# A change to a kernel

A Trainium2 kernel in Tile for eight cores. Each change is traced through the code before it is run; then its result is given, and at the end why.

## The inputs

From the reference program:

~~~python
kernel_name = 'mk_adj_ffn_d1_adj_r2_b4f3a0'
_drawn_inputs = setup_float32
def setup_float32(seed: int=0):
    np.random.seed(seed)
    _w = jnp.asarray
    def _rec_inputs():
        import jax
        import jax.numpy as jnp
        _gk = jax.random.key(0)
        x = -0.0002928 + 1 * jax.random.normal(jax.random.fold_in(_gk, 1), (3327, 256), jnp.float32)
        _a = jax.random.bernoulli(jax.random.fold_in(_gk, 2), 0.00480914, (3327, 3327))
        _af = _a.astype(jnp.float32)
        adj = _af
        return (x, adj)
    x, adj = _rec_inputs()
    def _L0_gnn_setup():
        import jax, jax.numpy as jnp
        import numpy as np
        N = 4096
        D_IN = 256
        HEADS = 8
        DPH = 256 // HEADS
        EDGE_P = 0.01
        key = jax.random.key(0)
        k1, k2, k3 = jax.random.split(key, 3)
        H = jax.random.normal(k1, (N, D_IN), dtype=jnp.float32)
        adj = (jax.random.uniform(k2, (N, N)) < EDGE_P).astype(jnp.float32)
        limit = float(np.sqrt(6.0 / (D_IN + DPH)))
        W = jax.random.uniform(k3, (HEADS, D_IN, DPH), jnp.float32, -limit, limit)
        b = jnp.zeros((HEADS, DPH), jnp.float32)
        return {'H': H, 'adj': adj, 'W': W, 'b': b}
    _L0_gnn_all = _L0_gnn_setup()
    _L0_gnn_in = {k: v for k, v in _L0_gnn_all.items() if k in ('W', 'b')}
    del _L0_gnn_all
    def _L0_ffn_setup():
        import jax, jax.numpy as jnp
        import numpy as np
        B, S, D, H, E = (4, 512, 256, 1024, 8)
        key = jax.random.key(0)
        ks = jax.random.split(key, 7)
        scale = 1.0 / np.sqrt(D)
        return {'x': jax.random.normal(ks[0], (B, S, D), dtype=jnp.float32), 'Wg': jax.random.normal(ks[1], (D, E), dtype=jnp.float32) * scale, 'bg': jnp.zeros((E,), dtype=jnp.float32), 'W1': jax.random.normal(ks[2], (E, D, H), dtype=jnp.float32) * scale, 'b1': jnp.zeros((E, H), dtype=jnp.float32), 'W2': jax.random.normal(ks[3], (E, H, D), dtype=jnp.float32) * (1.0 / np.sqrt(H)), 'b2': jnp.zeros((E, D), dtype=jnp.float32)}
    _L0_ffn_all = _L0_ffn_setup()
    _L0_ffn_in = {k: v for k, v in _L0_ffn_all.items() if k in ('Wg', 'bg', 'W1', 'b1', 'W2', 'b2')}
    del _L0_ffn_all
    return {'x': x, 'adj': adj, 'L0_gnn_W': _L0_gnn_in['W'], 'L0_gnn_b': _L0_gnn_in['b'], 'L0_ffn_Wg': _L0_ffn_in['Wg'], 'L0_ffn_bg': _L0_ffn_in['bg'], 'L0_ffn_W1': _L0_ffn_in['W1'], 'L0_ffn_b1': _L0_ffn_in['b1'], 'L0_ffn_W2': _L0_ffn_in['W2'], 'L0_ffn_b2': _L0_ffn_in['b2']}
def setup_float32(seed=0):
    import zlib
    import numpy as np
    out = dict(_drawn_inputs(seed))
    spreads = {'L0_gnn_b': (0.0, 0.403),
     'L0_ffn_bg': (0.0, 0.721),
     'L0_ffn_b1': (0.0, 0.8),
     'L0_ffn_b2': (0.0, 0.8)}
    factors = {}
    for name, (base, spread) in spreads.items():
        noise = np.random.default_rng([zlib.crc32(name.encode()), seed]).standard_normal(out[name].shape)
        drawn = base * np.exp(spread * noise) if base else spread * noise
        out[name] = jnp.asarray(drawn.astype(out[name].dtype))
    for name, factor in factors.items():
        out[name] = (out[name] * factor).astype(out[name].dtype)
    return out
def setup_inputs():
    return {k: jnp.asarray(v).astype(jnp.bfloat16) for k, v in setup_float32(0).items()}
~~~

## The kernel

This version passes the check below. Parts that the changes do not touch are left out, as marked.

~~~python
import numpy as np
import ml_dtypes
import concourse.bass as bass
import concourse.tile as tile
from concourse import mybir
from concourse.libnrt import PhysicalAddress, get_dma_mask_from_physical, logical_to_physical_core_id
F32, BF16, F16, I32 = mybir.dt.float32, mybir.dt.bfloat16, mybir.dt.float16, mybir.dt.int32
ALU = mybir.AluOpType
ACTF = mybir.ActivationFunctionType
AX = mybir.AxisListType
ET = mybir.EngineType
N, D, E, H = 3327, 256, 8, 1024
TP, NT = 104, 4
R = TP * NT
NC = 26
GROUPS = [(c, min(c + 4, NC)) for c in range(0, NC, 4)]
CAP = 64
NOV = 6
EARLY = 5
NJ = 2 * NOV
NQ = 7
NL = E // 2 + NOV
SLOTS = NQ * 2 * CAP
FAR = 4096.0
CODE = 512
EPS = 1e-5
def row_start(r):
    return r * (N - R) // 7
def input_shard_spec():
    return {}
def _consts():
    c = np.zeros((128, 128 + TP + 128 + 128 + TP), np.float32)
    c[:, :128] = np.eye(128)
    k, m = np.meshgrid(np.arange(TP), np.arange(TP), indexing="ij")
    c[:TP, 128:128 + TP] = (k < m)
    c[:, 128 + TP:256 + TP] = 1.0
    c[:, 256 + TP:384 + TP] = 1.0 / D
    c[:, 384 + TP:] = np.eye(128)[:, :TP]
    c[TP, 384 + TP:] = 1.0
    w8 = np.tile(8.0 - np.arange(E), NT)
    late = np.arange(E) >= EARLY
    jr = (np.arange(NJ)[:, None] - NOV * late[None, :]).reshape(-1)
    thr = np.tile(np.arange(1, NOV + 1) * CAP, E)
    ex = (np.arange(E)[None, :] - EARLY * (np.arange(NJ) >= NOV)[:, None]).reshape(-1)
    k64 = CODE * np.arange(E) - 2048 - (FAR + CAP * (E - 1)) - CAP * NOV * late
    f = np.concatenate([w8, jr, thr, ex, np.arange(E) != EARLY, k64])
    f = np.broadcast_to(f, (128, f.size))
    f = np.concatenate([f, np.arange(128)[:, None] + 128 * np.arange(NL)[None, :]], axis=1)
    return c.astype(ml_dtypes.bfloat16), np.ascontiguousarray(f.astype(np.float32))
def kernel(tc, ins, outs):
    nc = tc.nc
    V, S, G, PE = nc.vector, nc.scalar, nc.gpsimd, nc.tensor
    out = outs[0]
    x, adj = ins["x"], ins["adj"]
    cb, cf = _consts()
    cb_d = nc.inline_tensor(cb, name="cb")
    cf_d = nc.inline_tensor(cf, name="cf")
    with (
        tc.sbuf_pool(name="const", bufs=1) as cp,
        tc.sbuf_pool(name="big", bufs=1) as bp,
        tc.sbuf_pool(name="work", bufs=3) as wp,
        tc.psum_pool(name="pp", bufs=1) as pp,
        tc.manual_schedule(),
    ):
        cbf = cp.tile([128, cb.shape[1]], BF16, name="cbf")
# ... lines 66 to 70 left out
        xr = bp.tile([128, NC, D], BF16, name="xr")
        at = bp.tile([128, NC, R], BF16, name="at")
        def chunk_row(c):
            return 128 * c - (c >= 4)
        def load_x(c0, c1, eng=S):
            lo = chunk_row(c0)
            eng.dma_start(xr[:, c0:c1, :], x[lo:lo + (c1 - c0) * 128, :].rearrange("(c p) d -> p c d", p=128))
        def load_adj(c0, c1):
            lo = chunk_row(c0)
            nc.sync.dma_start_transpose(at[:, c0:c1, :], adj[bass.ds(start, R), lo:lo + (c1 - c0) * 128])
        xl = bp.tile([TP + 1, NT, D], BF16, name="xl")
        gw = cp.tile([128, 2, 8, 32], BF16, name="gw")
        gwf = [gw[:, k, :, :].rearrange("p h e -> p (h e)") for k in range(2)]
        br = cp.tile([82, 128], BF16, name="br")
        wg = cp.tile([128, 2, E], BF16, name="wg")
        bg = cp.tile([128, E], BF16, name="bg")
        cfs = cp.tile([128, cf.shape[1]], F32, name="cfs")
        G.dma_start(br[0:64, :], ins["L0_ffn_b1"][:, :].rearrange("e (c p) -> (e c) p", p=128))
        G.dma_start(br[64:80, :], ins["L0_ffn_b2"][:, :].rearrange("e (c p) -> (e c) p", p=128))
        G.dma_start(br[80:82, :], ins["L0_gnn_b"][:, :].rearrange("h e -> (h e)").rearrange("(c p) -> c p", p=128))
        G.dma_start(wg[:], ins["L0_ffn_Wg"][:, :].rearrange("(k p) e -> p k e", p=128))
        G.dma_start(xl[TP:TP + 1, :, :], ins["L0_gnn_b"][:, :].rearrange("h e -> (h e)").unsqueeze(0).unsqueeze(0)
                    .broadcast_to([1, NT, D]))
        G.dma_start(bg[:], ins["L0_ffn_bg"][:].unsqueeze(0).broadcast_to([128, E]))
        def load_gw(k):
            nc.sync.dma_start(gw[:, k, :, :], ins["L0_gnn_W"][:, k * 128:(k + 1) * 128, :].rearrange("h p e -> p h e"))
        w1 = [bp.tile([128, n, 2, H], BF16, name=f"w1{i}") for i, n in enumerate((EARLY, E - EARLY))]
        w2 = [bp.tile([128, n, 8, D], BF16, name=f"w2{i}") for i, n in enumerate((EARLY, E - EARLY))]
        def at_place(w, p):
            return w[p // EARLY][:, p % EARLY]
        pmi = cp.tile([1, 1], I32, name="pmi")
        def load_w(p, packed):
            e = nc.sync.snap((packed // 8 ** (7 - p)) % 8, min_val=0, max_val=7)
            nc.sync.dma_start(at_place(w1, p), ins["L0_ffn_W1"][bass.ds(e, 1)].rearrange("o (k p) h -> p (o k) h", p=128))
            nc.sync.dma_start(at_place(w2, p), ins["L0_ffn_W2"][bass.ds(e, 1)].rearrange("o (c p) d -> p (o c) d", p=128))
        load_x(0, 2, nc.sync)
        load_x(2, 4)
        load_x(4, 12)
        S.preload_act_table_set("natural_log_exp_and_others")
        pid = nc.sync.partition_id()
        start = nc.sync.snap((pid * (N - R)) // 7, min_val=0, max_val=N - R)
        load_adj(*GROUPS[0])
        load_adj(*GROUPS[1])
        nc.sync.dma_start(cbf[:], cb_d[:, :])
        load_x(*GROUPS[3], nc.sync)
        load_gw(0)
        load_gw(1)
        load_adj(*GROUPS[2])
        nc.sync.dma_start(xl[0:TP, :, :], x[bass.ds(start, R), :].rearrange("(t p) d -> p t d", t=NT))
        load_x(*GROUPS[4], nc.sync)
        load_adj(*GROUPS[3])
        load_x(*GROUPS[5], nc.sync)
        def load_rest():
            load_adj(*GROUPS[4])
            load_x(*GROUPS[6], nc.sync)
            load_adj(*GROUPS[5])
            nc.sync.dma_start(cfs[:], cf_d[:, :])
            packed = nc.values_load(pmi[0:1, 0:1], engines=(ET.SP,), min_val=0, max_val=8 ** 8 - 1)
            load_adj(*GROUPS[6])
            for p in range(E):
                load_w(p, packed)
        codes = cp.tile([128, E * CAP], F16, name="codes")
        iota = cp.tile([128, NJ * CAP], F16, name="iota")
        ident16 = cp.tile([TP, TP], F16, name="ident16")
        w8v = cfs[0:TP, 0:32].rearrange("p (t e) -> p t e", e=E)
        jrs = cfs[:, 32:128].rearrange("p (j e) -> p j e", e=E)
        thrs = cfs[:, 128:176].rearrange("p (e i) -> p e i", i=NOV)
        exs = cfs[:, 176:272].rearrange("p (j e) -> p j e", e=E)
        on8 = cfs[:, 272:280]
        k64 = cfs[:, 280:288]
        iop = cfs[:, 288:288 + NL]
        wov1 = bp.tile([128, 4, 2, H], BF16, name="wov1")
        wov2 = bp.tile([128, 4, 8, D], BF16, name="wov2")
        xn = bp.tile([128, NC, D], BF16, name="xn")
        zt = bp.tile([128, 2, R], BF16, name="zt")
        epst = cp.tile([128, 1], F32, name="epst")
        G.memset(epst[:], EPS)
        warm = cp.tile([128, 512], BF16, name="warm")
        V.memset(warm[:], 0.0)
        zrow = warm[0:1, 0:64]
        x2 = [pp.tile([TP, 2, D], F32, name=f"x2{i}") for i in range(2)]
        def misc(shape, dtype, name):
            return pp.tile(shape, dtype, name=name, tag="misc")
        wps = misc([128, 512], F32, "wps")
        for _ in range(15):
            PE.matmul(wps[:], lhsT=warm[:, 0:128], rhs=warm[:], start=True, stop=True)
        def rstd_of(var, n, p, tag):
            r = wp.tile([p, n], F32, name="rstd", tag=tag)
            S.activation(r[:], var, ACTF.Ln, bias=epst[0:p, :])
            S.activation(r[:], r[:], ACTF.Exp, scale=-0.5)
            return r
        NE = ["AVGA", "VAGA"] + ["AAGV"] * 4 + ["VA"]
        def stats(g, prev):
            c0, c1 = GROUPS[g]
            n = c1 - c0
            st = wp.tile([128, n, 6], F32, name="st", tag="st")
            mv = wp.tile([128, n, 2], F32, name="mv", tag="mv")
            for i in range(n):
                V.bn_stats(st[:, i, :], xr[:, c0 + i, :])
                if i == 1 and prev is not None:
                    minus(*prev)
                if g >= 2:
                    next(steps, None)
            for i in range(n):
                V.bn_aggr(mv[:, i, :], st[:, i, :])
                if g >= 2:
                    next(steps, None)
            return mv
        def scales(g, mv):
            n = GROUPS[g][1] - GROUPS[g][0]
            rstd = rstd_of(mv[:, :, 1], n, 128, "rstd")
            nmr = wp.tile([128, n], F32, name="nmr", tag="nmr")
            return mv, rstd, nmr
        def minus(mv, rstd, nmr):
            V.scalar_tensor_tensor(nmr[:], mv[:, :, 0], -1.0, rstd[:], op0=ALU.mult, op1=ALU.mult)
        def norm(g, sts):
            mv, rstd, nmr = sts
            c0, c1 = GROUPS[g]
            for c in range(c0, c1):
                i = c - c0
                m = NE[g][i]
                if m == "A":
                    S.activation(xn[:, c, :], xr[:, c, :], ACTF.Identity,
                                 bias=nmr[:, i:i + 1], scale=rstd[:, i:i + 1])
                else:
                    (V if m == "V" else G).tensor_scalar(
                        xn[:, c, :], xr[:, c, :], mv[:, i, 0:1], rstd[:, i:i + 1],
                        op0=ALU.subtract, op1=ALU.mult)
                if c == 4:
                    V.memset(xn[0:1, c, :], 0.0)
        nbc = cp.tile([128, E, 10], F32, name="nbc")
        nbp = cp.tile([128, E, 10], F32, name="nbp")
        bp8 = cp.tile([128, 4, 10, E], F32, name="bp8")
        gbc = cp.tile([128, 2], F32, name="gbc")
        ia = cp.tile([128, E, E], F32, name="ia")
        ib = cp.tile([128, E, E], F32, name="ib")
        G.iota(ia[:], [[1, E], [0, E]], base=0, channel_multiplier=0, allow_small_or_imprecise_dtypes=True)
        G.iota(ib[:], [[0, E], [1, E]], base=0, channel_multiplier=0, allow_small_or_imprecise_dtypes=True)
        r0 = cp.tile([128, E, E], F32, name="r0")
        r1 = cp.tile([128, E, E], F32, name="r1")
        place = cp.tile([128, E], F32, name="place")
        op8 = cp.tile([128, E, E], F32, name="op8")
        crow = cp.tile([1, NT * E], BF16, name="crow")
        lrow = cp.tile([128, E], F32, name="lrow")
        eights = cp.tile([1, E], F32, name="eights")
        G.memset(eights[:], 8.0)
        xlt = bp.tile([128, 2, R], BF16, name="xlt")
        wgh = cp.tile([128, 2, 2, E], BF16, name="wgh")
        gh = cp.tile([128, 2, 2, E], BF16, name="gh")
        with (
            tc.psum_pool(name="ptr", bufs=2) as ptr,
            tc.psum_pool(name="pz", bufs=1) as pz,
        ):
            zps = [pz.tile([128, R], F32, name=f"zps{k}") for k in range(2)]
            def mac(c):
                for k in range(2):
                    PE.matmul(zps[k][:], lhsT=xn[:, c, k * 128:(k + 1) * 128], rhs=at[:, c, :],
                              start=(c == 0), stop=(c == NC - 1))
            def split(dst, src):
                V.tensor_copy(dst[:, 0, :, :], src)
                V.tensor_tensor(dst[:, 1, :, :], src, dst[:, 0, :, :], op=ALU.subtract)
            pr = {}
            def prep_a():
                pr["cm"] = misc([128, 128], BF16, "cmpb")
                PE.transpose(pr["cm"][:, 0:82], br[:], ident[0:82, 0:82])
                pr["wtp"] = ptr.tile([128, 2, D], BF16, name="wtp", tag="tr")
                for a in range(2):
                    for k in range(2):
                        PE.transpose(pr["wtp"][:, a, k * 128:(k + 1) * 128], gwf[k][:, a * 128:(a + 1) * 128], ident)
            def prep_b():
                pb = pr["cm"]
                V.tensor_scalar(nbc[:, :, 0:8], pb[:, 0:64].rearrange("p (e c) -> p e c", c=8),
                                -1.0, None, op0=ALU.mult)
                V.tensor_scalar(nbc[:, :, 8:10], pb[:, 64:80].rearrange("p (e c) -> p e c", c=2),
                                -1.0, None, op0=ALU.mult)
                V.tensor_copy(gbc[:], pb[:, 80:82])
                pr["wt"] = cp.tile([128, 2, D], BF16, name="wt")
                S.copy(pr["wt"][:], pr["wtp"][:])
            def places():
                b1 = bg[:].unsqueeze(1).broadcast_to([128, E, E])
                b0 = bg[:].unsqueeze(2).broadcast_to([128, E, E])
                r2 = cp.tile([128, E, E], F32, name="r2")
                pm = cp.tile([1, E, E], F32, name="pm")
                pr1 = cp.tile([1, E], F32, name="pr1")
                pr2 = cp.tile([1, E], F32, name="pr2")
# ... lines 256 to 270 left out
            def biases(h):
                G.tensor_tensor(bp8[:], op8[:, 4 * h:4 * h + 4].unsqueeze(2).broadcast_to([128, 4, 10, E]),
                                nbc[:].rearrange("p e c -> p c e").unsqueeze(1).broadcast_to([128, 4, 10, E]), op=ALU.mult)
            def biases2(h):
                V.tensor_reduce(nbp[:, 4 * h:4 * h + 4, :], bp8[:], axis=AX.X, op=ALU.add)
            def prep_c():
                pr["cm"] = misc([128, E], F32, "cm")
                for k in range(2):
                    PE.matmul(pr["cm"][:], lhsT=onesd, rhs=wg[:, k, :], start=(k == 0), stop=(k == 1))
                pr["xl"] = ptr.tile([128, 2, R], BF16, name="xltp", tag="tr")
                for k in range(2):
                    for t in range(NT):
                        PE.transpose(pr["xl"][:, k, t * TP:(t + 1) * TP], xl[0:TP, t, k * 128:(k + 1) * 128],
                                     ident[0:TP, 0:TP])
            def prep_d():
                wgc = cp.tile([128, 2, E], F32, name="wgc")
                V.tensor_tensor(wgc[:], wg[:], pr["cm"][:].unsqueeze(1).broadcast_to([128, 2, E]), op=ALU.subtract)
                split(wgh, wgc[:])
                for k in range(2):
                    S.activation(xlt[:, k, :], pr["xl"][:, k, :], ACTF.Identity, bias=gbc[:, k:k + 1])
            def prep_e():
                gp = misc([128, 2, E], F32, "gp")
                wt = pr["wt"]
                for k in range(2):
                    for a in range(2):
                        for h in range(2):
                            PE.matmul(gp[:, k, :], lhsT=wt[:, a, k * 128:(k + 1) * 128], rhs=wgh[:, h, a, :],
                                      start=(a == 0 and h == 0), stop=(a == 1 and h == 1))
                pr["gp"] = gp
            def prep_f():
                gs = cp.tile([128, 2, E], F32, name="gs")
                V.tensor_copy(gs[:], pr["gp"][:])
                split(gh, gs[:])
            def prep_x2():
                for i in range(2):
                    PE.matmul(x2[i][:].rearrange("p t d -> p (t d)"), lhsT=ident1,
                              rhs=xl[:, 2 * i:2 * i + 2, :].rearrange("p t d -> p (t d)"), start=True, stop=False)
            def prep_lg():
                lg = misc([TP, NT, 2, E], F32, "lg")
                PE.matmul(lg[:].rearrange("p t h e -> p (t h e)"), lhsT=ones[0:1, 0:TP], rhs=zrow,
                          start=True, stop=False)
                for t in range(NT):
                    for k in range(2):
                        PE.matmul(lg[:, t, :, :], lhsT=xlt[:, k, t * TP:(t + 1) * TP], rhs=wgh[:, :, k, :],
                                  start=False, stop=False)
                return lg
            steps = places()
            sts = {}
            NG = len(GROUPS)
# ... lines 320 to 354 left out
            HR = R // 2
# ... lines 356 to 358 left out
        G.iota(codes[:], [[CODE, E], [1, CAP]], base=-2048, channel_multiplier=0, allow_small_or_imprecise_dtypes=True)
        G.iota(iota[:], [[1, NJ * CAP]], base=E * CAP, channel_multiplier=0, allow_small_or_imprecise_dtypes=True)
        G.tensor_copy(ident16[:], ident[0:TP, 0:TP])
        xn2 = bp.tile([TP, NT, D], BF16, name="xn2")
        P = bp.tile([TP, NT, SLOTS], BF16, name="P")
        PT = bp.tile([128, NQ, R], BF16, name="PT")
        slB = bp.tile([128, R], F16, name="slB")
        xs = bp.tile([128, NQ, 2, 128], BF16, name="xs")
        yb = bp.tile([128, NQ, D], BF16, name="yb")
        with (
            tc.psum_pool(name="ph", bufs=2) as ph,
            tc.psum_pool(name="p1", bufs=1) as p1,
        ):
            def misc2(shape, dtype, name):
                return p1.tile(shape, dtype, name=name, tag="yt")
            st2 = cp.tile([TP, NT, 6], F32, name="st2")
            mv2 = cp.tile([TP, NT, 2], F32, name="mv2")
# ... lines 376 to 383 left out
            def dummies(n):
                d = ph.tile([128, 512], F32, name="dmy", tag="hp")
                for _ in range(n):
                    PE.matmul(d[:], lhsT=warm[:, 0:128], rhs=warm[:], start=True, stop=True)
# ... lines 388 to 393 left out
            ls = cp.tile([TP, NT, E], F32, name="ls")
            V.tensor_copy(ls[:], lg[:, :, 0, :])
            for t in range(NT):
                V.bn_aggr(mv2[:, t, :], st2[:, t, :])
            V.tensor_tensor(ls[:], ls[:], lg[:, :, 1, :], op=ALU.add)
            rstd2 = rstd_of(mv2[:, :, 1], NT, TP, "rstd2")
            l = cp.tile([TP, NT, E], F32, name="l")
            V.tensor_tensor(l[:], ls[:], rstd2[:].unsqueeze(2).broadcast_to([TP, NT, E]), op=ALU.mult)
            nmr2 = cp.tile([TP, NT], F32, name="nmr2")
            V.tensor_tensor(l[:], l[:], bg[0:TP, :].unsqueeze(1).broadcast_to([TP, NT, E]), op=ALU.add)
            V.scalar_tensor_tensor(nmr2[:], mv2[:, :, 0], -1.0, rstd2[:], op0=ALU.mult, op1=ALU.mult)
            mx = cp.tile([TP, NT], F32, name="mx")
            V.tensor_reduce(mx[:], l[:], axis=AX.X, op=ALU.max)
            def xn2_of(t):
                S.activation(xn2[:, t, :], x2[t // 2][:, t % 2, :], ACTF.Identity,
                             bias=nmr2[:, t:t + 1], scale=rstd2[:, t:t + 1])
            xn2_of(0)
            xn2_of(1)
            def bct(a, p=TP):
                return a.unsqueeze(2).broadcast_to([p, NT, E])
            oh = cp.tile([TP, NT, E], F32, name="oh")
            ohb = cp.tile([TP, NT, E], BF16, name="ohb")
            fi = cp.tile([TP, NT], F32, name="fi")
            V.tensor_tensor(oh[:], l[:], bct(mx[:]), op=ALU.is_equal)
            V.tensor_tensor(oh[:], oh[:], w8v, op=ALU.mult)
            V.tensor_reduce(fi[:], oh[:], axis=AX.X, op=ALU.max)
            V.tensor_tensor(ohb[:], w8v, bct(fi[:]), op=ALU.is_equal)
            PE.matmul(cnt[0:TP, 0, :], lhsT=tri, rhs=ohb[:].rearrange("p t e -> p (t e)"), start=False, stop=False)
# ... lines 422 to 426 left out
            dl = cp.tile([TP, NT, E], F32, name="dl")
            V.tensor_tensor(dl[:], l[:], bct(mx[:]), op=ALU.subtract)
            S.activation(dl[:], dl[:], ACTF.Exp)
            xn2_of(2)
            xn2_of(3)
            se = cp.tile([TP, NT], F32, name="se")
            sc16 = cp.tile([TP, NT], F16, name="sc16")
            scs = cp.tile([128, NQ], F32, name="scs")
            rs = cp.tile([TP, NT, E], F32, name="rs")
            rr = cp.tile([TP, NT], F32, name="rr")
            V.tensor_tensor(rs[:], rk, ohb[:], op=ALU.mult)
            V.tensor_reduce(rr[:], rs[:], axis=AX.X, op=ALU.add)
            um = cp.tile([TP, NT], F32, name="um")
            slo = cp.tile([TP, NT], F32, name="slo")
            M = E * CAP
            def one_hots(lo, hi):
                for t in range(NT):
                    V.tensor_scalar(P[:, t, lo:hi], codes[0:TP, lo:hi], rr[:, t:t + 1], None, op0=ALU.is_equal)
            one_hots(0, 128)
            V.tensor_reduce(se[:], dl[:], axis=AX.X, op=ALU.add)
            with nc.allow_low_precision(reason="score in fp16"):
                V.reciprocal(sc16[:], se[:])
            ge = cp.tile([128, E, NOV], F32, name="ge")
            ke = cp.tile([128, E], F32, name="ke")
            ki = cp.tile([128, E], F32, name="ki")
            kx = cp.tile([128, E], F32, name="kx")
            kp = cp.tile([128, E], F32, name="kp")
            kb = cp.tile([TP, E], F32, name="kb")
            ct = cp.tile([128, E], F32, name="ct")
            lm = cp.tile([TP, NT, E], F32, name="lm")
            lim = cp.tile([TP, NT], F32, name="lim")
            shi = cp.tile([TP, NT], F32, name="shi")
            sl16 = cp.tile([TP, NT], F16, name="sl16")
            a0 = cp.tile([128, NJ, E], F32, name="a0")
            a1 = cp.tile([128, NJ, E], F32, name="a1")
            bov = cp.tile([128, 6, 10], F32, name="bov")
            bpr = bp8
            exf = cp.tile([1, NJ + 3], F32, name="exf")
            exi = cp.tile([1, NJ + 3], I32, name="exi")
            def bj(a):
                return a.unsqueeze(1).broadcast_to([128, NJ, E])
            def block_biases(js, ks):
                n = len(js)
                G.tensor_tensor(bpr[:, 0:n], a0[:, js[0]:js[0] + n].unsqueeze(2).broadcast_to([128, n, 10, E]),
                                nbp[:].rearrange("p e c -> p c e").unsqueeze(1).broadcast_to([128, n, 10, E]),
                                op=ALU.mult)
                return lambda: V.tensor_reduce(bov[:, ks[0]:ks[0] + n], bpr[:, 0:n], axis=AX.X, op=ALU.add)
            def late_one_hots(q, j):
                lo = q * 128
                for t in range(NT):
                    yield V.tensor_scalar(P[:, t, lo:lo + 128], iota[0:TP, j * CAP:j * CAP + 128], shi[:, t:t + 1], None,
                                          op0=ALU.is_equal)
            def last_tables():
                V.tensor_tensor(r0[:], op8[:], cnt[:, 1, 0:E].unsqueeze(1).broadcast_to([128, E, E]), op=ALU.mult)
                yield V.tensor_tensor(lm[:], ohb[:], lrow[0:TP, :].unsqueeze(1).broadcast_to([TP, NT, E]), op=ALU.mult)
                V.tensor_reduce(ct[:], r0[:], axis=AX.X, op=ALU.add)
                yield V.tensor_reduce(lim[:], lm[:], axis=AX.X, op=ALU.add)
                V.tensor_tensor(ge[:], ct[:].unsqueeze(2).broadcast_to([128, E, NOV]), thrs, op=ALU.is_gt)
                yield V.tensor_tensor(um[:], rr[:], lim[:], op=ALU.is_ge)
                V.tensor_reduce(ke[:], ge[:], axis=AX.X, op=ALU.add)
                yield V.scalar_tensor_tensor(slo[:], lim[:], -0.875, rr[:], op0=ALU.mult, op1=ALU.add)
                V.tensor_tensor_scan(ki[:], on8, ke[:], 0.0, op0=ALU.mult, op1=ALU.add)
                yield V.tensor_scalar(slo[:], slo[:], 312.0, None, op0=ALU.add)
                V.tensor_tensor(kx[:], ki[:], ke[:], op=ALU.subtract)
                yield V.tensor_tensor(a1[:], jrs, bj(ki[:]), op=ALU.is_ge)
                V.tensor_tensor(a0[:], jrs, bj(kx[:]), op=ALU.is_ge)
                yield V.scalar_tensor_tensor(kp[:], kx[:], float(CAP), k64, op0=ALU.mult, op1=ALU.subtract)
                V.tensor_tensor(a0[:], a0[:], a1[:], op=ALU.subtract)
                yield V.tensor_tensor(r1[0:TP], op8[0:TP].rearrange("p a e -> p e a"),
                                      kp[0:TP, :].unsqueeze(1).broadcast_to([TP, E, E]), op=ALU.mult)
                bias = block_biases(range(4), range(4))
                V.tensor_tensor(a1[0:1], a0[0:1], exs[0:1], op=ALU.mult)
                V.tensor_scalar(exf[:, NJ + 2:NJ + 3], ki[0:1, EARLY - 1:EARLY], -4.0, 0.0, op0=ALU.add, op1=ALU.max)
                V.tensor_copy(exf[:, NJ:NJ + 1], ki[0:1, EARLY - 1:EARLY])
                yield V.tensor_reduce(kb[:], r1[0:TP], axis=AX.X, op=ALU.add)
                V.tensor_reduce(exf[:, 0:NJ], a1[0:1], axis=AX.X, op=ALU.add)
                V.tensor_copy(exf[:, NJ + 1:NJ + 2], ki[0:1, E - 1:E])
                V.tensor_tensor(exf[:, NJ + 2:NJ + 3], exf[:, NJ + 2:NJ + 3], ki[0:1, E - 1:E], op=ALU.add)
                yield V.tensor_tensor(rs[:], ohb[:], kb[:].unsqueeze(1).broadcast_to([TP, NT, E]), op=ALU.mult)
                V.tensor_copy(exi[:], exf[:])
                yield V.tensor_reduce(shi[:], rs[:], axis=AX.X, op=ALU.add)
                V.scalar_tensor_tensor(slo[:], um[:], FAR, slo[:], op0=ALU.mult, op1=ALU.add)
                yield V.tensor_tensor(shi[:], shi[:], rr[:], op=ALU.add)
                yield V.scalar_tensor_tensor(shi[:], um[:], -FAR, shi[:], op0=ALU.mult, op1=ALU.add)
                V.tensor_tensor(sl16[:], slo[:], shi[:], op=ALU.min)
                yield from late_one_hots(4, 0)
                yield bias()
                broadcast_slots()
                yield from late_one_hots(5, 2)
                for q in (0, 1, 2, 4, 3, 5):
                    yield unsort_table(q, q)
            def broadcast_slots():
                sp = misc2([128, R], F32, "sp")
                for t in range(NT):
                    PE.matmul(sp[:, t * TP:(t + 1) * TP], lhsT=sl16[:, t:t + 1].broadcast_to([TP, 128]),
                              rhs=ident16[:], start=True, stop=True)
                S.copy(slB[:], sp[:])
            def unsort_table(q, ql):
                V.tensor_scalar(PT[:, q, :], slB[:], iop[:, ql:ql + 1], None, op0=ALU.is_equal)
            held = {}
            TILES = {
                "xp": lambda: p1.tile([128, 2 * 128 + 1], F32, name="xp", tag="xp"),
                "hp0": lambda: ph.tile([128, 8, CAP], F32, name="hp", tag="hp"),
                "hp1": lambda: ph.tile([128, 8, CAP], F32, name="hp", tag="hp"),
                "ht0": lambda: wp.tile([128, 8, CAP + 1], BF16, name="ht", tag="ht"),
                "ht1": lambda: wp.tile([128, 8, CAP + 1], BF16, name="ht", tag="ht"),
                "yp0": lambda: p1.tile([128, 2, CAP + 1], F32, name="yp", tag="yp"),
                "yp1": lambda: misc([128, 2, CAP + 1], F32, "yp1"),
                "ysq": lambda: wp.tile([128, 2, 128], BF16, name="ysq", tag="ysq"),
                "c1": lambda: wp.tile([128, 2], F32, name="c1", tag="c1"),
                "yt": lambda: p1.tile([128, D], BF16, name="yt", tag="yt"),
            }
            def tile_of(key):
                return held[key] if held else TILES[key]()
            def sort_first():
                xpa = p1.tile([128, 128], F32, name="xpa", tag="xp")
                xpb = p1.tile([128, 128], F32, name="xpb", tag="yp")
                for k, xp in enumerate((xpa, xpb)):
                    for t in range(NT):
                        PE.matmul(xp[:], lhsT=xn2[:, t, k * 128:(k + 1) * 128], rhs=P[:, t, 0:128],
                                  start=(t == 0), stop=(t == NT - 1))
                    (S.copy if k == 0 else V.tensor_copy)(xs[:, 0, k, :], xp[:])
                one_hots(128, 256)
                one_hots(256, M)
            def counts():
                for t in range(NT):
                    PE.matmul(cnt[:, 1, 0:E], lhsT=ones[0:TP, :], rhs=ohb[:, t, :], start=(t == 0), stop=(t == NT - 1))
            def scores(q, dst):
                for t in range(NT):
                    PE.matmul(dst, lhsT=P[:, t, q * 128:(q + 1) * 128], rhs=sc16[:, t:t + 1],
                              start=(t == 0), stop=(t == NT - 1))
            def sort(q):
                xp = tile_of("xp")
                for k in range(2):
                    for t in range(NT):
                        PE.matmul(xp[:, k * 128:(k + 1) * 128], lhsT=xn2[:, t, k * 128:(k + 1) * 128],
                                  rhs=P[:, t, q * 128:(q + 1) * 128], start=(t == 0), stop=(t == NT - 1))
                scores(q, xp[:, 256:257])
                S.copy(xs[:, q, :, :].rearrange("p k s -> p (k s)"), xp[:, 0:256])
                S.copy(scs[:, q:q + 1], xp[:, 256:257])
            def stage1(k, ex, lst):
                V.tensor_copy(wov1[:, k % 4, :, :], w1[lst][:, bass.ds(ex, 1)].rearrange("p o k h -> p (o k) h"))
            def stage2(k, ex, lst):
                (V if k % 2 == 0 else G).tensor_copy(
                    wov2[:, k % 4, :, :], w2[lst][:, bass.ds(ex, 1)].rearrange("p o c d -> p (o c) d"))
            def main_block(p):
                return p // 2, p % 2, at_place(w1, p), at_place(w2, p), nbp[:, p, :]
            def late_block(k):
                return 4 + k // 2, k % 2, wov1[:, k % 4], wov2[:, k % 4], bov[:, k, :]
            hts, yss = {}, {}
            def ffn1(blk, first=False):
                q, i, w1e, _, nb = blk
                hp = tile_of(f"hp{i}")
                ht = tile_of(f"ht{i}")
                hts[q, i] = ht
                for k, c in ([(k, c) for k in range(2) for c in range(8)] if first else
                             [(k, c) for c in range(8) for k in range(2)]):
                    PE.matmul(hp[:, c, :], lhsT=w1e[:, k, c * 128:(c + 1) * 128],
                              rhs=xs[:, q, k, i * CAP:(i + 1) * CAP],
                              start=(k == 0 and (c == 0 or not first)), stop=(k == 1 and (c == 7 or not first)))
                G.tensor_scalar(ht[:, :, CAP], nb[:, 0:8], -1.0, None, op0=ALU.mult)
                V.tensor_tensor(ht[:, :, 0:CAP], hp[:], nb[:, 0:8].unsqueeze(2).broadcast_to([128, 8, CAP]),
                                op=ALU.max)
            def ffn2(blk, quick=False):
                q, i, _, w2e, nb = blk
                ht = hts.pop((q, i))
                yp = tile_of(f"yp{i}")
                for d in range(2):
                    for c in range(8):
                        PE.matmul(yp[:, d, :], lhsT=w2e[:, c, d * 128:(d + 1) * 128], rhs=ht[:, c, :],
                                  start=(c == 0), stop=(c == 7))
                if i == 0:
                    yss[q] = tile_of("ysq")
                if quick:
                    for d in range(2):
                        V.tensor_scalar(yss[q][:, d, i * CAP:(i + 1) * CAP], yp[:, d, 0:CAP], yp[:, d, CAP:CAP + 1],
                                        nb[:, 8 + d:9 + d], op0=ALU.add, op1=ALU.subtract)
                    return
                c1 = tile_of("c1")
                V.tensor_tensor(c1[:], yp[:, :, CAP], nb[:, 8:10], op=ALU.subtract)
                for d in range(2):
                    S.activation(yss[q][:, d, i * CAP:(i + 1) * CAP], yp[:, d, 0:CAP], ACTF.Identity,
                                 bias=c1[:, d:d + 1])
            def back(q, quick=False):
                ysq = yss.pop(q)
                yt = tile_of("yt")
                for d in range(2):
                    PE.transpose(yt[:, d * 128:(d + 1) * 128], ysq[:, d, :], ident)
                if quick:
                    S.activation(yb[:, q, 0:128], yt[:, 0:128], ACTF.Copy, scale=scs[:, q:q + 1])
                    V.tensor_scalar(yb[:, q, 128:256], yt[:, 128:256], scs[:, q:q + 1], None, op0=ALU.mult)
                else:
                    S.activation(yb[:, q, :], yt[:], ACTF.Copy, scale=scs[:, q:q + 1])
            def unsort(q, stop=False):
                for t in range(NT):
                    PE.matmul(x2[t // 2][:, t % 2, :], lhsT=PT[:, q, t * TP:(t + 1) * TP], rhs=yb[:, q, :],
                              start=False, stop=(stop and t % 2 == 1), skip_group_check=True)
            WHY = "a sum over the places of one-hot row times place number"
            def late_pair(lst, j):
                _, ex = nc.values_load_multi_w_load_instructions(
                    exi[0:1, lst * NOV + j:lst * NOV + j + 2], engines=(ET.DVE, ET.Pool), min_val=0,
                    max_val=(EARLY, E - EARLY)[lst] - 1, skip_runtime_bounds_check_because=WHY)
                for i in range(2):
                    stage1(4 + i, ex[i], lst)
                    stage2(4 + i, ex[i], lst)
                jj = lst * NOV + j
                bias = block_biases(range(jj, jj + 2), range(4, 6))
                bias()
                for _ in late_one_hots(6, jj):
                    pass
                unsort_table(6, 4 + jj // 2)
                sort(6)
                ffn1(late_block(4))
                ffn1(late_block(5))
                ffn2(late_block(4))
                ffn2(late_block(5))
                back(6)
                unsort(6)
            ORDER = [main_block(p) for p in range(6)] + [late_block(0), late_block(1), main_block(6),
                                                         late_block(2), late_block(3), main_block(7)]
            SORT = {0: 1, 2: 2, 4: 3, 5: 4, 7: 5}
            BACK = {3: 0, 5: 1, 7: 2, 9: 4}
            UNSORT = {7: 0, 8: 1, 9: 2, 11: 4}
            FILL = [1, 4, 4, 5, 5, 4, 3] + [1] * 8
            sort_first()
            fill = last_tables()
            ALLE = (ET.PE, ET.DVE, ET.Activation, ET.Pool)
            for n, blk in enumerate(ORDER):
                ffn1(blk, first=(n == 0))
                if n == 0:
                    counts()
                    sp0 = p1.tile([128, 1], F32, name="sp0", tag="yp")
                    scores(0, sp0[:])
                    S.copy(scs[:, 0:1], sp0[:])
                if n == 4:
                    _, exa = nc.values_load_multi_w_load_instructions(
                        exi[0:1, 0:4], engines=(ET.DVE, ET.Pool), min_val=0, max_val=EARLY - 1,
                        skip_runtime_bounds_check_because=WHY)
                    extra = nc.values_load(exi[0:1, NJ + 2:NJ + 3], engines=ALLE, min_val=0, max_val=2 * NOV)
                if n in SORT:
                    sort(SORT[n])
                if n >= 1:
                    ffn2(ORDER[n - 1])
                for _ in range(FILL[n]):
                    next(fill, None)
                if n in (5, 8):
                    k = 0 if n == 5 else 2
                    for kk in (k, k + 1):
                        stage1(kk, exa[kk], 0)
                    for kk in (k + 1, k):
                        stage2(kk, exa[kk], 0)
                if n in BACK:
                    back(BACK[n])
                if n in UNSORT:
# ... lines 681 to 684 left out
            ffn2(ORDER[-1], quick=True)
            unsort(5)
            held.update({key: make() for key, make in TILES.items()})
            with tc.If(extra > 0):
                na = nc.values_load(exi[0:1, NJ:NJ + 1], engines=ALLE, min_val=0, max_val=NOV)
                nb = nc.values_load(exi[0:1, NJ + 1:NJ + 2], engines=ALLE, min_val=0, max_val=NOV)
                with tc.If(na > 4):
                    late_pair(0, 4)
                for j in (0, 2, 4):
                    with tc.If(nb > j):
                        late_pair(1, j)
            held.clear()
            back(3, quick=True)
            unsort(3, stop=True)
            fin = bp.tile([TP, NT * D], BF16, name="fin")
            S.copy(fin[:, 0:2 * D], x2[0][:].rearrange("p t d -> p (t d)"))
            V.tensor_copy(fin[:, 2 * D:], x2[1][:].rearrange("p t d -> p (t d)"))
        every = bp.tile([TP, 7, NT * D], BF16, name="every")
        def store(r, src):
            nc.sync.dma_start(out[row_start(r):row_start(r) + R, :].rearrange("(t p) d -> p t d", t=NT),
                              src.rearrange("p (t d) -> p t d", t=NT))
        with tc.collective(replica_groups=[list(range(8))], shared_outs=[every[:]], sems=8) as cc:
            for arm in tc.SwitchCoreId([ET.Pool, ET.SP], n=256):
                rank = arm.logical % 8
                phys = [logical_to_physical_core_id(arm.logical - rank + r, arm.node_id_4) for r in range(8)]
# ... lines 710 to 721 left out
~~~

## The check

Each version is built for the chip and then run in the instruction-level simulator with its race detector on. The run must end, and the outputs must be finite and agree with the reference within bounds. A version can fail by a data race, a semaphore race, a deadlock, NaN or inf, wrong values, a read of memory that it has not written, or a refusal by the build. The simulator fills memory that was never written with NaN and refuses most reads of bytes that still belong to an earlier tile. Tile gives a tile its slot at its first write; tiles of one tag take their slots in the order in which the code first writes them, while other ready work may be reordered; a deadlock over slots is found when the kernel is built.

## Change 1, to the kernel above

~~~diff
--- before.py
+++ after.py
@@ -17,9 +17,9 @@
 CAP = 64
 NOV = 6
 EARLY = 5
-NJ = 2 * NOV
+NJ = NOV + 4
 NQ = 7
-NL = E // 2 + NOV
+NL = (E + NJ) // 2
 SLOTS = NQ * 2 * CAP
 FAR = 4096.0
 CODE = 512
@@ -38,11 +38,10 @@
     c[:, 384 + TP:] = np.eye(128)[:, :TP]
     c[TP, 384 + TP:] = 1.0
     w8 = np.tile(8.0 - np.arange(E), NT)
-    late = np.arange(E) >= EARLY
-    jr = (np.arange(NJ)[:, None] - NOV * late[None, :]).reshape(-1)
+    jr = np.repeat(np.arange(NJ), E)
     thr = np.tile(np.arange(1, NOV + 1) * CAP, E)
-    ex = (np.arange(E)[None, :] - EARLY * (np.arange(NJ) >= NOV)[:, None]).reshape(-1)
-    k64 = CODE * np.arange(E) - 2048 - (FAR + CAP * (E - 1)) - CAP * NOV * late
+    ex = np.tile(np.arange(E), NJ)
+    k64 = CODE * np.arange(E) - 2048 - (FAR + CAP * (E - 1))
     f = np.concatenate([w8, jr, thr, ex, np.arange(E) != EARLY, k64])
     f = np.broadcast_to(f, (128, f.size))
     f = np.concatenate([f, np.arange(128)[:, None] + 128 * np.arange(NL)[None, :]], axis=1)
@@ -94,15 +93,13 @@
         G.dma_start(bg[:], ins["L0_ffn_bg"][:].unsqueeze(0).broadcast_to([128, E]))
         def load_gw(k):
             nc.sync.dma_start(gw[:, k, :, :], ins["L0_gnn_W"][:, k * 128:(k + 1) * 128, :].rearrange("h p e -> p h e"))
-        w1 = [bp.tile([128, n, 2, H], BF16, name=f"w1{i}") for i, n in enumerate((EARLY, E - EARLY))]
-        w2 = [bp.tile([128, n, 8, D], BF16, name=f"w2{i}") for i, n in enumerate((EARLY, E - EARLY))]
-        def at_place(w, p):
-            return w[p // EARLY][:, p % EARLY]
+        w1 = bp.tile([128, E, 2, H], BF16, name="w1")
+        w2 = bp.tile([128, E, 8, D], BF16, name="w2")
         pmi = cp.tile([1, 1], I32, name="pmi")
         def load_w(p, packed):
             e = nc.sync.snap((packed // 8 ** (7 - p)) % 8, min_val=0, max_val=7)
-            nc.sync.dma_start(at_place(w1, p), ins["L0_ffn_W1"][bass.ds(e, 1)].rearrange("o (k p) h -> p (o k) h", p=128))
-            nc.sync.dma_start(at_place(w2, p), ins["L0_ffn_W2"][bass.ds(e, 1)].rearrange("o (c p) d -> p (o c) d", p=128))
+            nc.sync.dma_start(w1[:, p], ins["L0_ffn_W1"][bass.ds(e, 1)].rearrange("o (k p) h -> p (o k) h", p=128))
+            nc.sync.dma_start(w2[:, p], ins["L0_ffn_W2"][bass.ds(e, 1)].rearrange("o (c p) d -> p (o c) d", p=128))
         load_x(0, 2, nc.sync)
         load_x(2, 4)
         load_x(4, 12)
@@ -133,12 +130,14 @@
         iota = cp.tile([128, NJ * CAP], F16, name="iota")
         ident16 = cp.tile([TP, TP], F16, name="ident16")
         w8v = cfs[0:TP, 0:32].rearrange("p (t e) -> p t e", e=E)
-        jrs = cfs[:, 32:128].rearrange("p (j e) -> p j e", e=E)
-        thrs = cfs[:, 128:176].rearrange("p (e i) -> p e i", i=NOV)
-        exs = cfs[:, 176:272].rearrange("p (j e) -> p j e", e=E)
-        on8 = cfs[:, 272:280]
-        k64 = cfs[:, 280:288]
-        iop = cfs[:, 288:288 + NL]
+        jrs = cfs[:, 32:32 + NJ * E].rearrange("p (j e) -> p j e", e=E)
+        cfr = cfs[:, 32 + NJ * E:]
+        thrs = cfr[:, 0:48].rearrange("p (e i) -> p e i", i=NOV)
+        exs = cfr[:, 48:48 + NJ * E].rearrange("p (j e) -> p j e", e=E)
+        cfr = cfr[:, 48 + NJ * E:]
+        on8 = cfr[:, 0:8]
+        k64 = cfr[:, 8:16]
+        iop = cfr[:, 16:16 + NL]
         wov1 = bp.tile([128, 4, 2, H], BF16, name="wov1")
         wov2 = bp.tile([128, 4, 8, D], BF16, name="wov2")
         xn = bp.tile([128, NC, D], BF16, name="xn")
@@ -461,8 +460,9 @@
             a1 = cp.tile([128, NJ, E], F32, name="a1")
             bov = cp.tile([128, 6, 10], F32, name="bov")
             bpr = bp8
-            exf = cp.tile([1, NJ + 3], F32, name="exf")
-            exi = cp.tile([1, NJ + 3], I32, name="exi")
+            m4 = cp.tile([128, 1], F32, name="m4")
+            exf = cp.tile([1, NJ], F32, name="exf")
+            exi = cp.tile([1, NJ + 1], I32, name="exi")
             def bj(a):
                 return a.unsqueeze(1).broadcast_to([128, NJ, E])
             def block_biases(js, ks):
@@ -487,7 +487,9 @@
                 yield V.scalar_tensor_tensor(slo[:], lim[:], -0.875, rr[:], op0=ALU.mult, op1=ALU.add)
                 V.tensor_tensor_scan(ki[:], on8, ke[:], 0.0, op0=ALU.mult, op1=ALU.add)
                 yield V.tensor_scalar(slo[:], slo[:], 312.0, None, op0=ALU.add)
-                V.tensor_tensor(kx[:], ki[:], ke[:], op=ALU.subtract)
+                yield V.tensor_scalar(m4[:], ki[:, EARLY - 1:EARLY], 4.0, None, op0=ALU.max)
+                yield V.tensor_scalar(ki[:, EARLY:E], ki[:, EARLY:E], m4[:, 0:1], None, op0=ALU.add)
+                yield V.tensor_tensor(kx[:], ki[:], ke[:], op=ALU.subtract)
                 yield V.tensor_tensor(a1[:], jrs, bj(ki[:]), op=ALU.is_ge)
                 V.tensor_tensor(a0[:], jrs, bj(kx[:]), op=ALU.is_ge)
                 yield V.scalar_tensor_tensor(kp[:], kx[:], float(CAP), k64, op0=ALU.mult, op1=ALU.subtract)
@@ -496,14 +498,11 @@
                                       kp[0:TP, :].unsqueeze(1).broadcast_to([TP, E, E]), op=ALU.mult)
                 bias = block_biases(range(4), range(4))
                 V.tensor_tensor(a1[0:1], a0[0:1], exs[0:1], op=ALU.mult)
-                V.tensor_scalar(exf[:, NJ + 2:NJ + 3], ki[0:1, EARLY - 1:EARLY], -4.0, 0.0, op0=ALU.add, op1=ALU.max)
-                V.tensor_copy(exf[:, NJ:NJ + 1], ki[0:1, EARLY - 1:EARLY])
+                V.tensor_copy(exi[:, NJ:NJ + 1], ki[0:1, E - 1:E])
                 yield V.tensor_reduce(kb[:], r1[0:TP], axis=AX.X, op=ALU.add)
-                V.tensor_reduce(exf[:, 0:NJ], a1[0:1], axis=AX.X, op=ALU.add)
-                V.tensor_copy(exf[:, NJ + 1:NJ + 2], ki[0:1, E - 1:E])
-                V.tensor_tensor(exf[:, NJ + 2:NJ + 3], exf[:, NJ + 2:NJ + 3], ki[0:1, E - 1:E], op=ALU.add)
+                V.tensor_reduce(exf[:], a1[0:1], axis=AX.X, op=ALU.add)
                 yield V.tensor_tensor(rs[:], ohb[:], kb[:].unsqueeze(1).broadcast_to([TP, NT, E]), op=ALU.mult)
-                V.tensor_copy(exi[:], exf[:])
+                V.tensor_copy(exi[:, 0:NJ], exf[:])
                 yield V.tensor_reduce(shi[:], rs[:], axis=AX.X, op=ALU.add)
                 V.scalar_tensor_tensor(slo[:], um[:], FAR, slo[:], op0=ALU.mult, op1=ALU.add)
                 yield V.tensor_tensor(shi[:], shi[:], rr[:], op=ALU.add)
@@ -564,13 +563,14 @@
                 scores(q, xp[:, 256:257])
                 S.copy(xs[:, q, :, :].rearrange("p k s -> p (k s)"), xp[:, 0:256])
                 S.copy(scs[:, q:q + 1], xp[:, 256:257])
-            def stage1(k, ex, lst):
-                V.tensor_copy(wov1[:, k % 4, :, :], w1[lst][:, bass.ds(ex, 1)].rearrange("p o k h -> p (o k) h"))
-            def stage2(k, ex, lst):
+            def stage1(k, ex, places=E):
+                V.tensor_copy(wov1[:, k % 4, :, :],
+                              w1[:, 0:places][:, bass.ds(ex, 1)].rearrange("p o k h -> p (o k) h"))
+            def stage2(k, ex, places=E):
                 (V if k % 2 == 0 else G).tensor_copy(
-                    wov2[:, k % 4, :, :], w2[lst][:, bass.ds(ex, 1)].rearrange("p o c d -> p (o c) d"))
+                    wov2[:, k % 4, :, :], w2[:, 0:places][:, bass.ds(ex, 1)].rearrange("p o c d -> p (o c) d"))
             def main_block(p):
-                return p // 2, p % 2, at_place(w1, p), at_place(w2, p), nbp[:, p, :]
+                return p // 2, p % 2, w1[:, p], w2[:, p], nbp[:, p, :]
             def late_block(k):
                 return 4 + k // 2, k % 2, wov1[:, k % 4], wov2[:, k % 4], bov[:, k, :]
             hts, yss = {}, {}
@@ -622,19 +622,18 @@
                     PE.matmul(x2[t // 2][:, t % 2, :], lhsT=PT[:, q, t * TP:(t + 1) * TP], rhs=yb[:, q, :],
                               start=False, stop=(stop and t % 2 == 1), skip_group_check=True)
             WHY = "a sum over the places of one-hot row times place number"
-            def late_pair(lst, j):
+            def late_pair(j):
                 _, ex = nc.values_load_multi_w_load_instructions(
-                    exi[0:1, lst * NOV + j:lst * NOV + j + 2], engines=(ET.DVE, ET.Pool), min_val=0,
-                    max_val=(EARLY, E - EARLY)[lst] - 1, skip_runtime_bounds_check_because=WHY)
+                    exi[0:1, j:j + 2], engines=(ET.DVE, ET.Pool), min_val=0, max_val=E - 1,
+                    skip_runtime_bounds_check_because=WHY)
                 for i in range(2):
-                    stage1(4 + i, ex[i], lst)
-                    stage2(4 + i, ex[i], lst)
-                jj = lst * NOV + j
-                bias = block_biases(range(jj, jj + 2), range(4, 6))
+                    stage1(4 + i, ex[i])
+                    stage2(4 + i, ex[i])
+                bias = block_biases(range(j, j + 2), range(4, 6))
                 bias()
-                for _ in late_one_hots(6, jj):
+                for _ in late_one_hots(6, j):
                     pass
-                unsort_table(6, 4 + jj // 2)
+                unsort_table(6, 4 + j // 2)
                 sort(6)
                 ffn1(late_block(4))
                 ffn1(late_block(5))
@@ -647,7 +646,7 @@
             SORT = {0: 1, 2: 2, 4: 3, 5: 4, 7: 5}
             BACK = {3: 0, 5: 1, 7: 2, 9: 4}
             UNSORT = {7: 0, 8: 1, 9: 2, 11: 4}
-            FILL = [1, 4, 4, 5, 5, 4, 3] + [1] * 8
+            FILL = [2, 5, 6, 6, 6, 4, 3] + [1] * 8
             sort_first()
             fill = last_tables()
             ALLE = (ET.PE, ET.DVE, ET.Activation, ET.Pool)
@@ -662,7 +661,7 @@
                     _, exa = nc.values_load_multi_w_load_instructions(
                         exi[0:1, 0:4], engines=(ET.DVE, ET.Pool), min_val=0, max_val=EARLY - 1,
                         skip_runtime_bounds_check_because=WHY)
-                    extra = nc.values_load(exi[0:1, NJ + 2:NJ + 3], engines=ALLE, min_val=0, max_val=2 * NOV)
+                    extra = nc.values_load(exi[0:1, NJ:NJ + 1], engines=ALLE, min_val=0, max_val=NJ)
                 if n in SORT:
                     sort(SORT[n])
                 if n >= 1:
@@ -672,9 +671,9 @@
                 if n in (5, 8):
                     k = 0 if n == 5 else 2
                     for kk in (k, k + 1):
-                        stage1(kk, exa[kk], 0)
+                        stage1(kk, exa[kk], EARLY)
                     for kk in (k + 1, k):
-                        stage2(kk, exa[kk], 0)
+                        stage2(kk, exa[kk], EARLY)
                 if n in BACK:
                     back(BACK[n])
                 if n in UNSORT:
@@ -685,14 +684,9 @@
             ffn2(ORDER[-1], quick=True)
             unsort(5)
             held.update({key: make() for key, make in TILES.items()})
-            with tc.If(extra > 0):
-                na = nc.values_load(exi[0:1, NJ:NJ + 1], engines=ALLE, min_val=0, max_val=NOV)
-                nb = nc.values_load(exi[0:1, NJ + 1:NJ + 2], engines=ALLE, min_val=0, max_val=NOV)
-                with tc.If(na > 4):
-                    late_pair(0, 4)
-                for j in (0, 2, 4):
-                    with tc.If(nb > j):
-                        late_pair(1, j)
+            for j in (4, 6, 8):
+                with tc.If(extra > j):
+                    late_pair(j)
             held.clear()
             back(3, quick=True)
             unsort(3, stop=True)
~~~

### Trace

1. The hunks in order.
 - `NJ` 12 to 10, `NL` 10 to 9.
 - `_consts`: `jr`, `ex`, `k64` lose the late-list offsets.
 - `w1`, `w2`: two tiles each become one `[128, 8, ...]`; `load_w` indexes by `p`.
 - Views of `cfs` recut through `cfr`.
 - New `m4` `[128,1]`; `exf` `[1,10]`, `exi` `[1,11]`.
 - `last_tables`: `m4` and the in-place add to `ki[:, 5:8]`, two more instructions, three more yields; `exi[:, 10]` written directly from `ki`.
 - `stage1`, `stage2`, `main_block`, `late_pair` use a single list; `FILL` grows; `extra` moves to column 10.
 - The tail becomes three flat `tc.If(extra > j)`.

2. Constants and views. The row of `cf` is 32 + 80 + 48 + 80 + 8 + 8 + 9 = 265 columns. `jrs` is 32:112 and `cfr` starts at 112. `thrs` takes 112:160 and `exs` 160:240. The second `cfr` starts at 112 + 128 = 240, so `on8` is 240:248, `k64` 248:256, `iop` 256:265. `np.repeat(np.arange(10), 8)` gives j at `[j, e]`, and `np.tile(np.arange(8), 10)` gives e at `[j, e]`; both match `"p (j e)"`. Every view lands on its own constants.

3. Can the numbering exceed ten blocks? `ke` counts the multiples of 64 strictly below the count, at most floor((ct-1)/64), with counts summing to 416. The sum of `ke` is therefore at most 6. `on8` is 0 at index 5, so the scan restarts there: `ki[4]` is the early total a, and `ki[7]` the late total b. With a + b at most 6, max(a,4) + b is largest at a = 0, b = 6, which gives 10. `max_val=NJ` holds, `NOV=6` thresholds suffice, and the last pair j = 8 covers blocks 8 and 9.

4. The arithmetic of the merged list. `m4 = max(ki[4], 4)` precedes the add, and the add touches only 5..7, so its scalar is not disturbed. `kx = ki - ke` follows it. Trial: early `ke` = 0,1,0,0,0, late = 1,0,1. Scan: 0,1,1,1,1,1,1,2; m4 = 4; `ki` = 0,1,1,1,1,5,5,6; `kx` = 0,0,1,1,1,4,5,5. `jrs>=kx` minus `jrs>=ki` is one-hot at j = 0 for place 1, j = 4 for place 5, j = 5 for place 7, and zero elsewhere. The `exs` products sum to places 1, 5, 7. Columns 0..3 can name only early places or 0, so `max_val=EARLY-1` stays true for `exa`. With a = 5, b = 1, pair 4 holds an early and a late place, and its bound is E-1, which admits both.

5. Do the row numbers still match `iota`? The code of rank r at place e is 512e - 2048 + r by `codes`. `kp = 64*kx - k64`, and -k64 = -512e + 2048 + 4096 + 448. After adding `rr` and subtracting FAR when `um` is 1, `shi` = 64*kx + 448 + r. With r = 64 this is 512 + 64*kx, the start of block kx in `iota` with base 512. The removed `CAP*NOV*late` is replaced by m4 inside `kx`. Non-overflow rows get at least 4544, beyond `iota`'s last value 1151, and `slo` = 64e + r wins the minimum. The largest slot used is 1151; `iop` column 8 reaches 128*8 + 127 = 1151. `late_one_hots(6, 8)` reads `iota` 512:640, exactly its end. F16 represents these integers exactly. Numbers close; values agree.

6. Is `exi` written before its loads in issue order? Yields are now: lm 1, lim 2, um 3, slo 4, slo 5, m4 6, ki 7, kx 8, a1 9, kp 10, r1 11, kb 12, rs 13, shi-reduce 14. `exi[:,10]` is issued during the 12th `next`, `exi[:,0:10]` during the 14th. At n = 4 the loads come before that trip's fill; `FILL` 2+5+6+6 = 19 has run. Both writes precede. Columns 0..10 are all written, and `late_pair` reads at most 8:10.

7. The rest of the generator: `shi` 15 and 16, q=4 one-hots 17..20, bias 21, `broadcast_slots` in the 22nd along with the first q=5 one-hot, to 25, tables 26..31. Cumulative fill is 2, 7, 13, 19, 25, 29, 32. `sort(4)` at n = 5 and `sort(5)` at n = 7 find `P` issued. `ffn1(late_block(0))` at n = 6 finds `bov` from n = 4. All six tables are done at n = 6, and the first `unsort` is n = 7. Before the change the 19th `next` also fell at n = 4.

8. Slot order of tag "yt". At n = 3, `back(0)` writes `yt` in that tag, then at n = 4 `broadcast_slots` writes `sp` and `S.copy` drains it, then `back(1)` at n = 5. The one slot passes `yt`, `sp`, `yt`, each having its readers issued before the next first write. `sp` waits for `sl16`, which only earlier VectorE work produces. No cycle.

9. New operands on VectorE. `ki` written over its own `[128,3]` view uses identical addresses, not a partial overlap; `m4[:,0:1]` is a legal F32 per-partition scalar starting at partition 0 like the input. The Trainium skill's VectorE page warns that a small statistic used at once as the next scalar is read stale without a semaphore, so `m4` into the add is exactly that shape. These are tiles outside any `tile_critical`; the dependency tracking of tile accesses covers writer and reader and supplies the wait. The F32 to I32 copy into `exi` is an ordinary cast.

10. Joined weight tiles. 5 + 3 places equal 8, so their bytes are unchanged. Each `load_w` writes one distinct place. At n = 5 and 8 the dynamic read goes through `w1[:, 0:5]` and takes a place up to 4; place 5..7 loads are on other bytes. A wider tracked range would only add a wait on DMAs, which do not depend on these copies. `late_pair` reads `w1[:, 0:8]`, all written by SP loads traced earlier. No stale byte is reachable.

11. Flat conditionals. The removed `If(extra > 0)` took with it loads of `na` and `nb`, whose columns no longer exist; no printed line still names them. `extra` is on the four engines of `ALLE`, as the removed outer condition required. extra = max(a,4)+b, so `extra > 4` runs pair 4 exactly when block 4 is used, and likewise 6 and 8. The pairs reuse `wov1[:,0:2]`, `bov[:,4:6]`, `P` q = 6 and the `held` tiles serially, each If being a discrete unit with tracked accesses. `unsort(6)` adds with `start=False`, and the stop remains with `unsort(3, stop=True)`.

12. Space. `cfs`, `iota`, `a0`, `a1`, `exf`, `exi` shrink by several hundred bytes; `m4` adds one small tile. PSUM is unchanged. The unseen lines could still name `at_place` or a dropped constant; they are not guessed at.

13. Weighing: no fault was met. The riskiest new access is the dynamic place read from the joined `w1` inside `late_pair`, closed by the one-hot sum with place at most 7 and by the tracked loads. The forecast is that the version should pass.

Verdict before the run: it passes the check (chance of passing: 88 in 100).

### Result

The version passed the check.

## Why change 1 passed

A near version read memory that it had not written, or went out of bounds:

~~~text
concourse.bass_interp.WorkerFailure: Worker process crashed during simulation: 1 (exit code 1), 2 (exit code 1), 3 (exit code 1), 4 (exit code 1), 5 (exit code 1), 6 (exit code 1), 7 (exit code 1), 8 (exit code 1)
Worker 1 raised RuntimeError: Attempt to read data for sbuf tensor P_496 (id: 79) accessed memory that's uninitialized
(The other workers' errors are in this exception's `raised`, and on stderr.)
~~~

From that version to this one:

~~~diff
--- before.py
+++ after.py
@@ -647,5 +647,5 @@
             BACK = {3: 0, 5: 1, 7: 2, 9: 4}
             UNSORT = {7: 0, 8: 1, 9: 2, 11: 4}
-            FILL = [1, 4, 4, 5, 5, 4, 3] + [1] * 8
+            FILL = [2, 5, 6, 6, 6, 4, 3] + [1] * 8
             sort_first()
             fill = last_tables()
~~~

The easiest place to break was the pacing of `last_tables` against `sort(4)`. The change adds three yields ahead of the late one-hots: `m4`, the add into `ki`, and `kx`, which had no yield before. The four `late_one_hots(4, 0)` steps thus move from the 14th–17th `next` to the 17th–20th. `sort(4)` runs at n = 5 before that trip's fill.

With `FILL = [1, 4, 4, 5, 5, 4, 3]` only 1+4+4+5+5 = 19 calls have run, so the one-hot for t = 3 is not yet issued and `P[:, 3, 512:640]` is unwritten. The message, an uninitialized read of "sbuf tensor P_496", fits this; it does not name the instruction, but the count leaves only `sort(4)`: blocks 0 to 3 are written in `one_hots` before the loop, and `sort(5)` comes after 26 calls, past the 25th, which completes its block.

`exi` was not the break there: its last write sits in the 14th call and exactly 14 precede the loads at n = 4.

`FILL = [2, 5, 6, 6, 6, 4, 3]` gives 25 calls before n = 5, past the 20th. The old list was enough in the kernel before the change because the 17th call completed the block. The deciding rule, from the code and the message: Python issue order must place each write of `P` before its reader, since the simulator refuses unwritten bytes.

On a chip. No chip run of this version is shown, and a pass in the simulator leaves that open.

The trace in hindsight. The forecast was right. Step 7 decided it: it placed the q=4 one-hots at calls 17..20 and the fill at 25 before n = 5, both confirmed by recount. Step 5 rests on the left-out lines that set `lrow`, which `slo` needs; step 10's "all written by SP loads traced earlier" rests on an unprinted call of `load_rest`, and no earlier step traced those loads. The pass settles both doubts, and the scalar read of `m4` in step 9, in the simulator only. Step 7 did not test what the old `FILL` would have done, which is 19 calls and the near version's fault.

To carry over. When a change adds yields to a generator that is stepped by a fixed fill list, recount the cumulative calls before each consumer and compare them with the call that issues the last write it reads.
